# A change to a kernel

A Trainium2 kernel in raw Bass. Each change is traced through the code before it is run; then its result is given, and at the end why.

## The inputs

The reference program's inputs, by name, type and shape:

~~~text
dense_ctx: float32 [512, 16]
ids: int32 [512, 39]
tbl_0: float32 [125000, 16]
tbl_1: float32 [1000, 16]
tbl_2: float32 [1250, 16]
tbl_3: float32 [12500, 16]
tbl_4: float32 [1250, 16]
tbl_5: float32 [1000, 16]
tbl_6: float32 [125000, 16]
tbl_7: float32 [1250, 16]
tbl_8: float32 [1000, 16]
tbl_9: float32 [1000, 16]
tbl_10: float32 [1000, 16]
tbl_11: float32 [12500, 16]
tbl_12: float32 [125000, 16]
tbl_13: float32 [12500, 16]
tbl_14: float32 [1250, 16]
tbl_15: float32 [125000, 16]
tbl_16: float32 [12500, 16]
tbl_17: float32 [1250, 16]
tbl_18: float32 [1250, 16]
tbl_19: float32 [125000, 16]
tbl_20: float32 [1250, 16]
tbl_21: float32 [1250, 16]
tbl_22: float32 [12500, 16]
tbl_23: float32 [1000, 16]
tbl_24: float32 [12500, 16]
tbl_25: float32 [125000, 16]
tbl_26: float32 [1250, 16]
tbl_27: float32 [125000, 16]
tbl_28: float32 [12500, 16]
tbl_29: float32 [125000, 16]
tbl_30: float32 [125000, 16]
tbl_31: float32 [1250, 16]
tbl_32: float32 [1000, 16]
tbl_33: float32 [125000, 16]
tbl_34: float32 [1000, 16]
tbl_35: float32 [125000, 16]
tbl_36: float32 [12500, 16]
tbl_37: float32 [1250, 16]
tbl_38: float32 [12500, 16]
W_top1: float32 [272, 512]
b_top1: float32 [512]
W_top2: float32 [512, 256]
b_top2: float32 [256]
W_top3: float32 [256, 1]
L0_rec_W0: float32 [1521, 128]
L0_rec_W1: float32 [4992, 128]
~~~

## The kernel

This version passes the check below. Parts that the changes do not touch are left out, as marked.

~~~python
from contextlib import ExitStack
import concourse.bass as bass
import concourse.mybir as mybir
import numpy as np
F = 39
D = 16
B = 512
O = 128
P = 128
TILES = B // P
PARTS = 3
R = PARTS * F
PAIRS = F * (F + 1) // 2
PT = 7
REST_T = PT - 1
REST_LO = slice(64, 64 + F)
SELECTS = 3
# ... lines 18 to 20 left out
CH = 512
CB = CH // D
CPT = P // CB
CHUNKS = TILES * CPT
SUBS = CH // P
SB = P // D
GW = F + 1
# ... lines 28 to 30 left out
B_RING = 2
DIRECT = [[1, 3, 5], [], [], []]
WHOLE = 3
Z_LAG = 2
Z_RING = 6
F_RING = 3
RING = LAG + 2
assert RING == PT
LOOK_P = 125
LOOK_CUT = 112
LOOK_MAX = 1250
LOOKS = [19, 19, 8, 8]
# ... lines 43 to 55 stand in the diff
GPC = len(G_AT)
GS = SUBS // GPC
HB = SB // 2
# ... lines 59 to 69 stand in the diff
MLP_AT = STEPS + LAG
ZS_AT = [112, 114]
HID1, HID2, DC = 512, 256, 16
H1T, H2T = HID1 // P, HID2 // P
CTX_CHUNK = 6
# ... lines 75 to 80 stand in the diff
SPLITS = [sum(not direct(q) for q in range(s)) for s in range(STEPS)]
DIRECT_STEPS = [s for s in range(STEPS) if direct(s)]
# ... lines 83 to 89 stand in the diff
    ACT, ALU = mybir.ActivationFunctionType, mybir.AluOpType
    rows_of = [tables[f].shape[0] for f in order]
    small = sum(n <= LOOK_MAX for n in rows_of)
# ... lines 93 to 102 left out
    look_banks = [(0, LOOK_SPLIT), (LOOK_SPLIT, small)]
    ids_groups = [[(lo, min(lo + IDS_GROUP, n)) for lo in range(0, n, IDS_GROUP)] for n in LOOKS]
    ids_jobs = [(t, j) for j in range(2) for t in range(2)] + [(t, j) for t in range(2) for j in range(2, len(ids_groups[0]))]
# ... lines 106 to 111 stand in the diff
        assert all(LOOKS[t] == LOOKS[late[0]] for t in late)
        looks.append((late, 0, LOOKS[late[0]]))
    look_class = [0, 1, 0][:len(looks)]
    embeds = [sum(len(banks) for banks in ((0, 0), (0, 0), *((0,) if LOOKS[q] else () for q in range(2, TILES)))[:t + 1])
              for t in range(TILES)]
    look_blocks = [class_blocks[k] for k in look_class]
    first_match = [sum(look_blocks[:j]) for j in range(len(looks) + 1)]
    split_no = {}
    for bt in range(TILES):
# ... lines 121 to 123 left out
    with ctx:
        def sb(name, shape, dt=f32):
            return ctx.enter_context(nc.sbuf_tensor(name, shape, dt))
        def bank(name):
# ... lines 128 to 134 stand in the diff
        feat_bytes = feat_mem.bitcast(u8).rearrange("p (s c w) -> p s c w", s=2, w=4)
        rest = sb("rest", [P, F * D])
        rest_top = rest[:, :].bitcast(bf16).rearrange("p (m d h) -> p m d h", d=D, h=2)
        parts = sb("parts", [P, D, PARTS, F], bf16)
        ctx_whole = sb("ctx_whole", [CTX_ROWS, 2, B])
        xs = sb("xs", [R, 2, P, D], bf16)
        factors = sb("factors", [P, F_RING, 2, CH])
        sel = sb("sel", [R, SELECTS + 2, P], bf16)
        id_half = sb("id_half", [P, P], f16)
        id16 = sb("id16", [P, P], bf16)
        id32 = sb("id32", [P, P])
        z = sb("z", [P, Z_RING, CH])
        z_hi = sb("z_hi", [P, RING, CH], f32r)
        z_lo = sb("z_lo", [P, RING, CH], f32r)
# ... lines 149 to 155 left out
        line = sb("line", [P, 2, D, GW])
        diag = sb("diag", [P, 2, CPT * SUBS, HB, GW])
        g = sb("g", [O, 2, GW, P])
        w1_sb = sb("w1_sb", [O, F, O])
        z1 = sb("z1", [O, B])
        z2 = sb("z2", [O, B])
        dt_sb = sb("dt_sb", [CTX_ROWS, B], f32r)
        direct_z = sb("direct_z", [P, WHOLE, CH])
        wt1_sb = sb("wt1_sb", [P, 2, HID1])
        wt1_hi = sb("wt1_hi", [P, 2, HID1], f32r)
        wt1c_sb = sb("wt1c_sb", [CTX_ROWS, HID1], f32r)
        wt2_sb = sb("wt2_sb", [P, H1T, HID2])
# ... lines 168 to 181 left out
        h1_lo = [z_lo[:, 5, 0:early], w0_halves[1], w0_halves[2], w0_halves[3]]
        y_sb = sb("y_sb", [1, B])
        numbers = sb("numbers", [P, sum(class_blocks) + 2])
# ... lines 185 to 191 stand in the diff
            taken[home] = at + size
            assert at + size <= homes[home].shape[1]
            return homes[home][:, at:at + size]
        table, table_top, table_bytes = [], [], []
        for (lo, hi), c in zip(classes, class_blocks):
# ... lines 197 to 199 left out
            table_top.append(mem.bitcast(bf16).rearrange("p (k n c d h) -> p k n c d h", k=PARTS, n=hi - lo, d=D, h=2))
        ids_half = lodge("g", TILES * (small + 1) // 2).bitcast(f16)[:, 0:TILES * small].rearrange("p (t f) -> p t f", t=TILES)
        look_words = [len(ts) * (hi - lo) * P // 2 for ts, lo, hi in looks]
# ... lines 203 to 212 stand in the diff
        b_bank = [bank(f"b_bank{j}") for j in range(B_RING)]
        l1_bank = [bank(f"l1_bank{j}") for j in range(2)]
        turn_bank = bank("turn_bank")
        g_bank = ctx.enter_context(nc.psum_tensor("g_bank", [P, 2, 512], f32))
# ... lines 217 to 224 stand in the diff
        table_in = [sem(f"table_in{k}") for k in range(len(classes))]
        table_split = sem("table_split")
        ids_cast = sem("ids_cast")
        ids_turned = sem("ids_turned")
        ids_taken = sem("ids_taken")
# ... lines 230 to 235 stand in the diff
        mlp_in = sem("mlp_in")
        gathered = {key: sem(f"gathered{key[0]}_{key[1]}") for key in split_no}
# ... lines 238 to 241 left out
        zero_src = sem("zero_src")
        rest1 = sem("rest1")
        rest2 = sem("rest2")
        kept = sem("kept")
        turn_filled = [sem(f"turn_filled{k}") for k in range(4)]
        turn_taken = [sem(f"turn_taken{k}") for k in range(4)]
        chunk0_taken = sem("chunk0_taken")
        lined = sem("lined")
        line_out = [sem(f"line_out{j}") for j in range(TILES)]
# ... lines 251 to 253 left out
        zeroed = sem("zeroed")
# ... lines 255 to 277 left out
        y_out = sem("y_out")
        block = ctx.enter_context(nc.Block())
# ... lines 280 to 285 stand in the diff
                        fills[0].append(("x", bt + 1, k))
            if (i := chunk_at(s, FILL_B)) is not None and (i + 1) % CPT:
                fills[0].append(("b", i + 1, 0))
# ... lines 289 to 294 left out
        fill = {job: (k, n) for k, jobs in enumerate(fills) for n, job in enumerate(jobs)}
        def after(sems, *job):
            k, n = fill[job]
# ... lines 298 to 325 stand in the diff
        def _(sp):
            def bring_table(k):
                for lo, hi in ((0, LOOK_CUT), (LOOK_CUT, LOOK_P)):
                    sp.dma_start(table[k][lo:hi, 0, :], small_tables[k][lo:hi, :]).then_inc(table_in[k], 16)
            sp.dma_start(ids_sb[:], ids).then_inc(ids_in, 16)
            sp.dma_start(id_half[:], ident_half).then_inc(turner_in, 16)
            sp.dma_start(numbers[:], row_numbers).then_inc(numbers_in, 16)
            bring_table(0)
            for k in range(1, len(classes)):
                bring_table(k)
            sp.dma_start(id16[:], ident16).then_inc(consts_in, 16)
            sp.dma_start(id32[:], ident32).then_inc(consts_in, 16)
            sp.dma_start(sel[:], select).then_inc(consts_in, 16)
            sp.dma_start(w0p[:], w0_pair.rearrange("t p o -> p t o")).then_inc(w0_in, 16)
            sp.dma_start(w0m, w0_mirror.rearrange("t p o -> p t o")).then_inc(w0_in, 16)
            def spread_lines(bt):
                sp.wait_ge(lined, line_pieces[bt + 1])
                sp.dma_start(lines[bt], line[:, bt % 2, :, :]).then_inc(line_out[bt], 16)
                sp.wait_ge(line_out[bt], 16)
                if bt >= 2:
                    sp.wait_ge(g_summed, CPT * GPC * (bt - 1))
# ... lines 347 to 369 stand in the diff
                    sp.dma_start(wt3_sb[:], wt3).then_inc(mlp_in, 16)
                    sp.dma_start(bt1_sb[:], bt1).then_inc(mlp_in, 16)
                    sp.dma_start(bt2_sb[:], bt2).then_inc(mlp_in, 16)
            sp.wait_ge(y_copied, 2)
            sp.dma_start(out.rearrange("b o -> o b"), y_sb[:]).then_inc(y_out, 16)
            sp.wait_ge(y_out, 16)
        @block.scalar
        def _(act):
# ... lines 378 to 386 stand in the diff
                if i >= F_RING:
                    act.wait_ge(product, PT * (i - F_RING + 1))
                k = fill[name, i, 0][0]
                nc.scalar.activation(factors[:, i % F_RING, "ab".index(name), :], turn_banks[k],
                                     ACT.Copy).then_inc(turn_taken[k], 1)
            def keep_line(bt, k):
                lo, hi = groups[bt][k]
# ... lines 394 to 401 stand in the diff
                lo, hi = ids_groups[t][j]
                act.wait_ge(ids_turned, job + 1)
                k = next(k for k, look in enumerate(looks) if t in look[0] and look[1] <= lo < look[2])
                nc.scalar.activation(ids16[k][:, looks[k][0].index(t), lo - looks[k][1]:hi - looks[k][1], :],
                                     ids_banks[job % len(ids_banks)][0:LOOK_P, 0:(hi - lo) * P].rearrange(
                                         "p (n b) -> p n b", b=P),
                                     ACT.Copy).then_inc(ids_taken, 1)
            def split_table(k, first, end):
                act.wait_ge(table_in[k], 32)
                nc.scalar.activation(table_top[k][:, 1:PARTS, :, first:end, :, 1].rearrange("p k n c d -> p k n (c d)"),
                                     table_bytes[k][:, 0:2, :, first * D:end * D], ACT.Copy).then_inc(table_split, 1)
            def embed(t):
                if t < 2:
                    act.wait_ge(looked_up, first_match[2])
                    banks = look_banks
# ... lines 417 to 423 stand in the diff
                    nc.scalar.activation(feat_top[:, t % 2, lo:hi, :, 1], found[:, :, 0, :], ACT.Copy)
                    nc.scalar.activation(
                        feat_bytes[:, t % 2, lo * D:hi * D, 0:2].rearrange("p (n d) w -> p n w d", d=D),
# ... lines 427 to 447 stand in the diff
            for job in range(ids_done[0], ids_done[1]):
                take_ids(job)
            split_table(1, 0, HALF_B)
# ... lines 451 to 478 stand in the diff
                at = SPLITS[s] % Z_RING
                act.wait_ge(product, s + 1)
                if s >= RING:
                    act.wait_ge(l1_used, s - RING + 1)
                nc.scalar.activation(z_hi[:, s % RING, :], z[:, at, :], ACT.Copy).then_inc(rounded, 1)
            def take_g(j):
# ... lines 485 to 490 left out
                nc.scalar.activation(to.rearrange("p m (k q) -> p m k q", k=2),
                                     g_bank[:, :, 0:GS * HB * GW].rearrange("p k (q m) -> p m k q", m=GW),
                                     ACT.Copy).then_inc(g_copied, 1)
# ... lines 494 to 498 left out
            def take_xit(i):
# ... lines 500 to 502 left out
                nc.scalar.activation(xit[:, i % 2, :], l1_bank[i % 2][:], ACT.Copy).then_inc(xit_copied, 1)
            def relu(m, k):
                lo, hi = GATE[m:m + 2]
                if m == 0 and k == 0:
                    act.wait_ge(mlp_in, 16 * 5)
                    act.wait_ge(s2_done, TILES - 1)
# ... lines 509 to 512 left out
            for s in range(LAST):
                bt, v = divmod(s, SPT)
                if s == CTX_AT:
                    act.wait_ge(ctx_in, 16 * 6)
                    nc.scalar.activation(dt_sb[:], ctx_whole[:, 0, :], ACT.Copy).then_inc(ctx_rounded, 1)
# ... lines 518 to 523 stand in the diff
                if bt + 1 < TILES:
                    for k, at in enumerate(SPLIT_AT[bt + 1]):
# ... lines 526 to 533 left out
                if s == TOP_AT[0]:
                    act.wait_ge(mlp_in, 16 * 5)
                    nc.scalar.activation(wt1_hi[:], wt1_sb[:], ACT.Copy).then_inc(top_rounded, 1)
                for j, (at, part) in enumerate(zip(ZS_AT, (z1, z2))):
                    if s == at:
                        act.wait_ge(z_copied, 2 * (TILES - 2) + 1 + j)
# ... lines 540 to 563 left out
                if s >= MLP_AT and (s - MLP_AT) % 2 == 0 and (s - MLP_AT) // 2 < H1T + H2T:
# ... lines 565 to 568 left out
                    if k < H1T:
                        act.wait_ge(mlp_act, k + 1)
                        nc.scalar.activation(h1_hi[k], h1[:, k, 0:early], ACT.Copy).then_inc(h1_rounded, 1)
            for k in range(H1T + H2T):
# ... lines 573 to 598 stand in the diff
                t, lo, hi = looks[k]
                first_number = sum(class_blocks[:look_class[k]])
                for c in range(first, end):
                    if c == 0:
                        dve.wait_ge(ids_taken, ids_done[k])
                    if k == 2 and c == 0:
                        dve.wait_ge(looked_up, first_match[1])
                    if c >= match_ring[k]:
                        dve.wait_ge(looked_up, first_match[k] + c - match_ring[k] + 1)
                    nc.vector.tensor_scalar(one_hot[k][c % match_ring[k]].rearrange("p t n b -> p (t n b)"),
                                            ids16[k].rearrange("p t n b -> p (t n b)"),
                                            numbers[0:LOOK_P, first_number + c:first_number + c + 1], None,
                                            ALU.is_equal).then_inc(matched, 1)
            def split_w0():
# ... lines 613 to 617 left out
                dve.wait_ge(w0_summed, 2)
# ... lines 619 to 640 stand in the diff
            nc.vector.tensor_copy(factors[:, 0, 1, :], b_bank[1][:]).then_inc(turn_taken[3], 1)
            def multiply(s):
# ... lines 643 to 654 left out
                if u < 2:
                    dve.wait_ge(*after(turn_taken, "ab"[u], i, 0))
# ... lines 657 to 663 left out
            def rest_z(s):
# ... lines 665 to 669 left out
                low, rows = (z_lo, slice(0, P)) if s % PT != REST_T else (z_hi, REST_LO)
                nc.vector.tensor_sub(low[rows, s % RING, :], z[rows, SPLITS[s] % Z_RING, :],
                                     z_hi[rows, s % RING, :].bitcast(f32)).then_inc(remainder, 1)
            def copy_pooled(bt):
                dve.wait_ge(g_copied, CPT * GPC * (bt + 1))
                if bt == 0:
                    dve.wait_ge(zeroed, 4)
                nc.vector.tensor_copy(z1[:, bt * P:(bt + 1) * P], g[:, bt % 2, F, :]).then_inc(z_copied, 1)
            def copy_z(bt):
                dve.wait_ge(s2_done, bt + 1)
                nc.vector.tensor_copy(z2[:, bt * P:(bt + 1) * P], s2_bank[:, 0:P]).then_inc(z_copied, 1)
# ... lines 681 to 691 stand in the diff
                    dve.wait_ge(ctx_rounded, 2)
                    for j, (part, lo) in enumerate([(dt_sb, 32), (wt1c_sb, 64)]):
# ... lines 694 to 733 left out
        def _(pe):
            def turn_ids(job):
# ... lines 736 to 739 left out
                for n in range(lo, hi):
                    last = nc.tensor.matmul(ids_banks[job % len(ids_banks)][0:LOOK_P, (n - lo) * P:(n - lo + 1) * P],
# ... lines 742 to 744 left out
            def look_up(k, first, end):
                ts, lo, hi = looks[k]
                for c in range(first, end):
                    pe.wait_ge(matched, first_match[k] + c + 1)
                    for j, t in enumerate(ts):
                        banks = look_banks if t < 2 else [(0, LOOKS[t])]
                        for n in range(lo, hi):
                            bank = next(x for x, b in enumerate(banks) if b[0] <= n < b[1])
                            at = (n - banks[bank][0]) * PARTS * D
                            last = nc.tensor.matmul(looked_banks[t][bank][:, at:at + PARTS * D],
                                                    one_hot[k][c % match_ring[k]][:, j, n - lo, :],
                                                    table_top[look_class[k]][:, :, n - lo, c, :, 1],
                                                    start=(t, bank) not in opened,
                                                    stop=c == look_blocks[k] - 1 and n == banks[bank][1] - 1)
                            opened.add((t, bank))
                    last.then_inc(looked_up, 1)
            def turn_free(*job):
                k, n = fill[job]
                if n:
# ... lines 764 to 773 stand in the diff
                                               id16[:])
                last.then_inc(turn_filled[fill["x", bt, k][0]], 1)
            def features_there(i):
# ... lines 777 to 782 stand in the diff
            def columns(bt, c):
                return xs[:, bt % 2, c * CB:(c + 1) * CB, :].rearrange("p b d -> p (b d)")
            def fill_factor(name, i):
# ... lines 786 to 788 left out
                nc.tensor.matmul(turn_banks[k], sel[:, SELECTS + "ab".index(name), :], columns(i // CPT, i % CPT),
                                 start=True, stop=True).then_inc(turn_filled[k], 1)
# ... lines 791 to 822 left out
            def turn_xi(i):
                pe.wait_ge(xi_copied, i + 1)
                for r in range(SUBS):
                    last = nc.tensor.transpose(l1_bank[i % 2][:, r * P:(r + 1) * P], xi[:, r * P:(r + 1) * P], id32[:])
                last.then_inc(xi_turned, 1)
            def g_block(j):
# ... lines 829 to 839 left out
                for q in range(GS):
                    r = n * GS + q
                    for h in range(2):
                        rows = slice(h * P // 2, (h + 1) * P // 2)
# ... lines 844 to 872 left out
            def split_mlp2(k):
                o = mlp_bank[H1T + k][:, 0:early]
                h = slice(k * P, (k + 1) * P)
                for kk in range(H1T):
# ... lines 877 to 882 left out
                    last = nc.tensor.matmul(o, wt2_lo[:, kk, h], h1_hi[kk], start=False, stop=kk == H1T - 1)
# ... lines 884 to 895 left out
            def mlp2(m, k):
                lo, hi = GATE[m:m + 2]
                for kk in range(H1T):
                    if k == 0:
                        pe.wait_ge(mlp_act, (H1T + H2T) * m + kk + 1)
                    last = nc.tensor.matmul(mlp_bank[H1T + k][:, 0:hi - lo], wt2_sb[:, kk, k * P:(k + 1) * P],
                                            h1[:, kk, lo:hi], start=kk == 0, stop=kk == H1T - 1)
                last.then_inc(mlp_mm, 1)
            def mlp3(m):
# ... lines 905 to 907 left out
                for k in range(H2T):
                    pe.wait_ge(mlp_act, (H1T + H2T) * m + H1T + k + 1)
                    last = nc.tensor.matmul(l1_bank[1][0:1, lo:hi], wt3_sb[:, k:k + 1], h2[:, k, lo:hi],
                                            start=k == 0, stop=k == H2T - 1)
                last.then_inc(mlp_mm, 1)
            def keep_warm(n, bank):
                for _ in range(n):
                    nc.tensor.matmul(bank[:], sel[:, 0, :], sel[:, 0:4, :].rearrange("p q c -> p (q c)"),
                                     start=True, stop=True)
# ... lines 917 to 933 left out
            look_up(1, 3, HALF_B)
# ... lines 935 to 950 stand in the diff
            for s in range(LAST):
                bt, v = divmod(s, SPT)
# ... lines 953 to 958 stand in the diff
                            turn_x(bt + 1, k)
# ... lines 960 to 967 left out
                if (i := chunk_at(s, FILL_B)) is not None and (i + 1) % CPT:
                    fill_factor("b", i + 1)
# ... lines 970 to 976 stand in the diff
                    fill_factor("a", CPT * (bt + 1))
                if bt + 1 < TILES and v == B_AT[bt + 1]:
# ... lines 979 to 1003 left out
def _factors():
    rows = [None] * P
    base_at = [list(range(F)), [*range(F, REST_LO.start), *range(REST_LO.stop, P)], list(range(REST_LO.start, REST_LO.stop))]
    second = np.zeros(P, bool)
    for k, base in enumerate(BASES):
# ... lines 1009 to 1012 left out
        rows[p] = [(n + x) % F for x in CHAIN]
    factors = np.full((SELECTS + 2, P), -1)
# ... lines 1015 to 1025 left out
    for at in base_at:
# ... lines 1027 to 1040 left out
def kernel(**inputs):
# ... lines 1042 to 1045 left out
    rows = [a[f"tbl_{f}"].shape[0] for f in range(F)]
    order = sorted(range(F), key=lambda f: rows[f])
    factors, pairs, second = _factors()
    w0 = a["L0_rec_W0"]
    w0_pair = np.zeros((PT, P, O), w0.dtype)
    w0_mirror = np.zeros((PT, P, O), w0.dtype)
    for t, p in zip(*np.nonzero(pairs[:, :, 1] >= 0)):
        n, m = (order[x] for x in pairs[t, p])
        w0_pair[t, p] = w0[n * F + m]
        if n != m:
            w0_mirror[t, p] = w0[m * F + n]
    small = [n for n in sorted(rows) if n <= LOOK_MAX]
    assert all(n % LOOK_P == 0 for n in small)
    blocks = sorted({n // LOOK_P for n in small})
    row_numbers = np.zeros((P, sum(blocks) + 2), np.float32)
# ... lines 1061 to 1068 stand in the diff
        "w1": a["L0_rec_W1"],
        "wt1": a["W_top1"],
# ... lines 1071 to 1078 left out
        "ident32": np.eye(P, dtype=np.float32),
    }
# ... lines 1081 to 1091 stand in the diff
    build(nc, tables=tables, small_tables=small_tables, order=order, lines=lines, out=out, **aps)
    y = run_bass_kernel_spmd(nc, [arrays], core_ids=[0]).results[0]["y"]
    return y[np.argsort(_batches())]
~~~

## The check

Each version is built for the chip and then run in the instruction-level simulator with its race detector on. The run must end, and the outputs must be finite and agree with the reference within bounds. A version can fail by a data race, a semaphore race, a deadlock, NaN or inf, wrong values, a read of memory that it has not written, or a refusal by the build. The simulator fills memory that was never written with NaN and refuses most reads of bytes that still belong to an earlier tile.

## Change 1, to the kernel above

~~~diff
--- before.py
+++ after.py
@@ -43,13 +43,19 @@
 LOOK_SPLIT = 9
 HALF_B = 5
 IDS_GROUP = 4
-CUTS = [[19, 34], [26, 33], [22, 31], [22, 31]]
+CUTS = [[19], [26, 33], [22, 31], [22, 31]]
 FREE_FIRST = 8
-WARM = (6, 3, 2)
+WARM = (9, 2)
+HALF = P // 2
 BETWEEN, BETWEEN_FROM = 2, 13
-PACED_FROM = 26
+PACED_FROM = 33
 PACE = (7, 8)
 W1_PIECES = 3
+W1_EARLY = 2
+UNPACK_AT = 5
+TURN_AT = 8
+LOOK_LAG = 1
+ZERO_AT = [2, 12, 16]
 COPY_XI = PT - 1 + LAG
 TURN_XI = COPY_XI + 2
 G_AT = [TURN_XI + 2, TURN_XI + 5]
@@ -59,11 +65,11 @@
 FILL_A = 4
 FILL_B = 3
 EMBED_AT = [10, SPT + 2]
-SPLIT_AT = [[], [8, 14, 19], [9, 16, 22], [9, 16, 22]]
-LINE_AT = [[1, 2, 3], [10, 16, 21], [11, 18, 24], [11, 18, 24]]
-X_AT = [[], [21, 22], [23, 24], [23, 24]]
-A_AT = [0, 24, 25, 25]
-B_AT = [0, 25, 26, 26]
+SPLIT_AT = [[], [10, 16, 21], [9, 16, 22], [9, 16, 22]]
+LINE_AT = [[1, 2, 7], [12, 18, 23], [11, 18, 24], [11, 18, 24]]
+X_AT = [[], [23, 24], [23, 24], [23, 24]]
+A_AT = [0, 25, 25, 25]
+B_AT = [0, 26, 26, 26]
 S2_AT = SPT - PT + G_AT[-1] + 1
 S2_STEPS = [SPT - 2] * (TILES - 2) + [16]
 TOP_AT = [64, 92, 113, 120, 121]
@@ -75,6 +81,7 @@
 CTX_AT = 9 * PT
 CTX_ROWS = 96
 XJ = 2
+X_LAST = [2, 1, 1, 1]
 LAST = MLP_AT + 2 * (H1T + H2T)
 def direct(s):
     return s % PT in DIRECT[s // (CPT * PT)]
@@ -83,7 +90,7 @@
 def chunk_at(s, offset):
     i, rest = divmod(s - offset, PT)
     return i if rest == 0 and 0 <= i < CHUNKS else None
-def build(nc, ids, row_numbers, small_tables, tables, order, dense_t, w0_pair, w0_mirror, w1,
+def build(nc, ids, row_numbers, small_tables, tables, merged, order, dense_t, w0_pair, w0_mirror, w1,
           wt1, bt1, wt2, bt2, wt3, select, ident_half, ident16, ident32, lines, out):
     f32, bf16, f16, f32r, i32, u8 = (mybir.dt.float32, mybir.dt.bfloat16, mybir.dt.float16, mybir.dt.float32r,
                                      mybir.dt.int32, mybir.dt.uint8)
@@ -106,6 +113,11 @@
     ids_jobs += [(t, j) for t in range(2, TILES) for j in range(len(ids_groups[t]))]
     ids_done = [4, 2 * len(ids_groups[0]), len(ids_jobs)]
     groups = [list(zip([0] + cuts, cuts + [F])) for cuts in CUTS]
+    packed = (F - small) // 2
+    assert F == small + 2 * packed and LOOKS[0] == CUTS[0][0] == small
+    rows_at = {(bt, k): slice(0, P) for bt in range(TILES) for k in range(len(groups[bt]))}
+    groups[0] = [(small, F), (0, small), (small, F)]
+    rows_at.update({(0, 0): slice(0, HALF), (0, 1): slice(0, P), (0, 2): slice(HALF, P)})
     looks = [((0, 1), *classes[0]), ((0, 1), *classes[1])]
     late = tuple(t for t in range(2, TILES) if LOOKS[t])
     if late:
@@ -128,7 +140,11 @@
             return ctx.enter_context(nc.psum_tensor(name, [P, 512], f32))
         def sem(name):
             return ctx.enter_context(nc.semaphore(name))
-        ids_sb = sb("ids_sb", [P, TILES, F], i32)
+        merged_at = 2 * packed * TILES
+        ids_sb = sb("ids_sb", [P, TILES * small + 2 * merged_at], i32)
+        small_ids = ids_sb[:, 0:TILES * small].rearrange("p (t f) -> p t f", f=small)
+        merged_ids = ids_sb[:, TILES * small:TILES * small + merged_at]
+        first_rows = ids_sb[:, TILES * small + merged_at:TILES * small + 2 * merged_at]
         feat = sb("feat", [P, 2, F * D])
         feat_mem = feat[:, :, :].rearrange("p s c -> p (s c)")
         feat_top = feat_mem.bitcast(bf16).rearrange("p (s m d h) -> p s m d h", s=2, d=D, h=2)
@@ -185,7 +201,9 @@
         g_mem = g[:, :, :, :].rearrange("p s m b -> p (s m b)")
         homes = {"g": g_mem, "factors": factors[:, :, :, :].rearrange("p i k c -> p (i k c)"),
                  "w1": w1_sb[:, :, :].rearrange("p m o -> p (m o)"), "z": z[:, :, :].rearrange("p k c -> p (k c)"),
-                 "wt1": wt1_sb[:, :, :].rearrange("p k h -> p (k h)"), "wt2": wt2_sb[:, :, :].rearrange("p k h -> p (k h)")}
+                 "wt1": wt1_sb[:, :, :].rearrange("p k h -> p (k h)"), "wt2": wt2_sb[:, :, :].rearrange("p k h -> p (k h)"),
+                 "diag": diag[:, :, :, :, :].rearrange("p i r b m -> p (i r b m)"),
+                 "direct_z": direct_z[:, :, :].rearrange("p k c -> p (k c)")}
         taken = {}
         def lodge(home, size):
             at = taken.get(home, 0)
@@ -203,10 +221,11 @@
         ids16 = [lodge(home, words)[0:LOOK_P].bitcast(mybir.dt.int16).rearrange("p (t n b) -> p t n b", t=len(look[0]), b=P)
                  for home, words, look in zip(("g", "factors", "wt1"), look_words, looks)]
         one_hot_mem = [[lodge(home, look_words[k]) for home in names]
-                       for k, names in enumerate((("z", "z", "wt2", "z"), ("w1", "w1", "w1", "factors")))]
+                       for k, names in enumerate((("z", "z", "wt2", "z", "diag", "diag", "diag", "diag"),
+                                                 ("w1", "w1", "w1", "factors", "direct_z")))]
         for words in look_words[2:]:
-            one_hot_mem.append([homes[home][:, at:at + words] for home in ("z", "wt2")
-                                for at in range(0, homes[home].shape[1] - words + 1, words)][:look_blocks[2]])
+            half = homes["diag"].shape[1] // 2
+            one_hot_mem.append([homes["wt2"][:, 0:words]] + [homes["diag"][:, half + c * words:half + (c + 1) * words] for c in range(2)])
         match_ring = [len(mem) for mem in one_hot_mem]
         one_hot = [[mem[0:LOOK_P].bitcast(bf16).rearrange("p (t n b) -> p t n b", t=len(ts), b=P)
                     for mem in one_hot_mem[k]] for k, (ts, lo, hi) in enumerate(looks)]
@@ -217,8 +236,8 @@
         g_banks = [g_bank[:, h, :] for h in range(2)]
         s2_bank = bank("s2_bank")
         turn_banks = [turn_bank[:], g_banks[1], l1_bank[1][:], b_bank[1][:]]
-        ids_banks = [turn_bank[:], g_banks[1], g_banks[0], s2_bank[:]]
-        looked_banks = [[b[:] for b in b_bank], [b[:] for b in l1_bank], [g_banks[0]], [s2_bank[:]]]
+        ids_banks = [turn_bank[:], g_banks[1], l1_bank[0][:], l1_bank[1][:]]
+        looked_banks = [[b[:] for b in b_bank], [g_banks[0], s2_bank[:]], [g_banks[0]], [s2_bank[:]]]
         ids_in = sem("ids_in")
         turner_in = sem("turner_in")
         numbers_in = sem("numbers_in")
@@ -230,6 +249,8 @@
         matched = sem("matched")
         looked_up = sem("looked_up")
         embedded = sem("embedded")
+        ids_based = sem("ids_based")
+        unpacked = sem("unpacked")
         consts_in = sem("consts_in")
         w0_in = sem("w0_in")
         w1_in = sem("w1_in")
@@ -280,6 +301,8 @@
         fills = [[("x", 0, 0)], [("x", 0, 1)], [("a", 0, 0)], [("b", 0, 0)]]
         for s in range(STEPS):
             bt, v = divmod(s, SPT)
+            if s == TURN_AT:
+                fills[0].append(("x", 0, 2))
             if bt + 1 < TILES:
                 for k, at in enumerate(X_AT[bt + 1]):
                     if v == at:
@@ -298,28 +321,48 @@
             return sems[k], n + 1
         def turn_bank_of(*job):
             return turn_banks[fill[job][0]]
+        def turned_half(k):
+            columns = turn_bank_of("x", 0, k)[0:R, :].bitcast(bf16)
+            if k < XJ:
+                columns = columns[:, 0:D // XJ * HALF]
+            return columns.rearrange("p (d b) -> p b d", b=HALF)
         line_pieces = [sum(len(groups[b]) for b in range(t)) for t in range(TILES + 1)]
         MLP_MM = H1T + H2T + 1
         mlp_bank = [*b_bank, l1_bank[0], s2_bank, *b_bank]
         @block.gpsimd
         def _(pool):
             pool.wait_ge(ids_in, 16)
+            pool.wait_ge(ids_based, 1)
+            def row_of(bt, n):
+                if n < small:
+                    return small_ids[:, bt, n:n + 1]
+                at = 2 * packed * bt + n - small
+                return merged_ids[:, at:at + 1]
             sent = 0
-            for bt in range(TILES):
+            for h, first in enumerate((small, small + packed)):
+                for j in range(packed):
+                    if sent >= FREE_FIRST:
+                        pool.wait_ge(looked_up, sent - FREE_FIRST + 1)
+                    nc.gpsimd.indirect_dma_start(
+                        feat[:, h, (first + j) * D:(first + j + 1) * D], None, merged,
+                        bass.IndirectOffsetOnAxis(merged_ids[:, h * packed + j:h * packed + j + 1], 0)
+                    ).then_inc(gathered[0, 2 * h], 16)
+                    sent += 1
+            for bt in range(1, TILES):
                 if bt >= 2:
-                    pool.wait_ge(*after(turn_filled, "x", bt - 2, XJ - 1))
+                    pool.wait_ge(*after(turn_filled, "x", bt - 2, X_LAST[bt - 2]))
                     pool.wait_ge(lined, line_pieces[bt - 1])
                 for k, (lo, hi) in enumerate(groups[bt]):
                     for n in range(max(lo, LOOKS[bt]), hi):
-                        if bt == 0 and sent >= FREE_FIRST:
-                            pool.wait_ge(looked_up, sent - FREE_FIRST + 1)
-                        if bt and sent < PACED_FROM:
-                            pool.wait_ge(looked_up, BETWEEN * (sent - BETWEEN_FROM))
-                        if bt and sent >= PACED_FROM:
+                        if bt == 1 and n == small + packed:
+                            pool.wait_ge(unpacked, 3)
+                        if sent < PACED_FROM:
+                            pool.wait_ge(looked_up, min(BETWEEN * (sent - BETWEEN_FROM), first_match[2]))
+                        else:
                             pool.wait_ge(l1_used, (sent - PACED_FROM) * PACE[0] // PACE[1] + 1)
                         nc.gpsimd.indirect_dma_start(
                             feat[:, bt % 2, n * D:(n + 1) * D], None, tables[order[n]],
-                            bass.IndirectOffsetOnAxis(ids_sb[:, bt, n:n + 1], 0)
+                            bass.IndirectOffsetOnAxis(row_of(bt, n), 0)
                         ).then_inc(gathered[bt, k], 16)
                         sent += 1
         @block.sync
@@ -347,23 +390,27 @@
                 for b in range(SB):
                     sp.dma_start(diag[b * D:(b + 1) * D, bt % 2, :, b % HB, :],
                                  lines[bt, b::SB].rearrange("r d m -> d r m")).then_inc(diag_in[bt % 2], 16)
-            sp.wait_ge(zeroed, 4)
+            def bring_w1(piece):
+                m = slice(piece * F // W1_PIECES, (piece + 1) * F // W1_PIECES)
+                sp.dma_start(w1_sb[:, m, :], w1.rearrange("(m n) o -> n m o", n=O)[:, m, :]).then_inc(w1_in, 16)
+            sp.wait_ge(looked_up, first_match[2])
+            for piece in range(W1_EARLY):
+                bring_w1(piece)
             sp.wait_ge(ones_set, 1)
             for i in range(CHUNKS):
                 if i:
                     sp.wait_ge(l1_used, PT * (i - 1) + 1)
                 if i % CPT == 0:
+                    if i < 2 * CPT:
+                        sp.wait_ge(zeroed, 2 * (i // CPT + 1))
                     spread_lines(i // CPT)
                 if i == CTX_CHUNK:
                     sp.wait_ge(ctx_zeroed, 1)
                     for lo in range(0, CTX_ROWS, 32):
                         sp.dma_start(ctx_whole[lo:lo + DC, 0, :], dense_t).then_inc(ctx_in, 16)
                         sp.dma_start(ctx_whole[lo:lo + DC, 1, :], wt1[2 * P:2 * P + DC, :]).then_inc(ctx_in, 16)
-                if i < W1_PIECES:
-                    if i == 0:
-                        sp.wait_ge(looked_up, first_match[-1])
-                    m = slice(i * F // W1_PIECES, (i + 1) * F // W1_PIECES)
-                    sp.dma_start(w1_sb[:, m, :], w1.rearrange("(m n) o -> n m o", n=O)[:, m, :]).then_inc(w1_in, 16)
+                if 1 <= i <= W1_PIECES - W1_EARLY:
+                    bring_w1(W1_EARLY + i - 1)
                 if i == W1_PIECES:
                     sp.dma_start(wt1_sb[:], wt1[0:2 * P, :].rearrange("(k p) h -> p k h", p=P)).then_inc(mlp_in, 16)
                     sp.dma_start(wt2_sb[:], wt2.rearrange("(k p) h -> p k h", p=P)).then_inc(mlp_in, 16)
@@ -378,9 +425,17 @@
             def take_x(bt, k, first=0, signal=None):
                 end = CB if signal else P
                 act.wait_ge(*after(turn_filled, "x", bt, k))
+                if bt == 0:
+                    act_x = turned_half(k)
+                    if k < XJ:
+                        end = min(end, HALF)
+                else:
+                    act_x = turn_bank_of("x", bt, k)[0:R, :].bitcast(bf16).rearrange("p (d b) -> p b d", b=P)
+                base = HALF if bt == 0 and k == XJ else 0
+                ds = slice(0, D) if bt == 0 and k == XJ else slice(k * D // XJ, (k + 1) * D // XJ)
                 nc.scalar.activation(
-                    xs[:, bt % 2, first:end, k * D // XJ:(k + 1) * D // XJ],
-                    turn_bank_of("x", bt, k)[0:R, :].bitcast(bf16).rearrange("p (d b) -> p b d", b=P)[:, first:end, :],
+                    xs[:, bt % 2, base + first:end, ds],
+                    act_x[:, first:end - base, :],
                     ACT.Copy).then_inc(signal or turn_taken[fill["x", bt, k][0]], 1)
             def take_factor(name, i):
                 act.wait_ge(*after(turn_filled, name, i, 0))
@@ -394,8 +449,9 @@
                 if bt >= 2:
                     act.wait_ge(line_out[bt - 2], 16)
                 act.wait_ge(rest1, split_no[bt, k] + 1)
-                nc.scalar.activation(line[:, bt % 2, :, lo:hi],
-                                     feat[:, bt % 2, lo * D:hi * D].rearrange("p (m d) -> p d m", d=D),
+                rows = rows_at[bt, k]
+                nc.scalar.activation(line[rows, bt % 2, :, lo:hi],
+                                     feat[rows, bt % 2, lo * D:hi * D].rearrange("p (m d) -> p d m", d=D),
                                      ACT.Copy).then_inc(lined, 1)
             def take_ids(job):
                 t, j = ids_jobs[job]
@@ -417,7 +473,7 @@
                 else:
                     act.wait_ge(looked_up, first_match[-1])
                     banks = [(0, LOOKS[t])]
-                    act.wait_ge(*after(turn_filled, "x", t - 2, XJ - 1))
+                    act.wait_ge(*after(turn_filled, "x", t - 2, X_LAST[t - 2]))
                     act.wait_ge(lined, line_pieces[t - 1])
                 for bank, (lo, hi) in enumerate(banks):
                     found = looked_banks[t][bank][:, 0:(hi - lo) * PARTS * D].rearrange("p (n k d) -> p n k d", k=PARTS, d=D)
@@ -427,21 +483,25 @@
                         found[:, :, 1:PARTS, :], ACT.Copy).then_inc(embedded, 1)
             def keep_top(bt, k):
                 lo, hi = groups[bt][k]
+                rows = rows_at[bt, k]
                 if lo < LOOKS[bt]:
                     act.wait_ge(embedded, embeds[bt])
-                if hi > LOOKS[bt]:
+                if bt == 0 and lo >= LOOKS[bt]:
+                    act.wait_ge(unpacked, 1 if k == 0 else 3)
+                elif hi > LOOKS[bt]:
                     act.wait_ge(gathered[bt, k], 16 * (hi - max(lo, LOOKS[bt])))
                 if bt:
-                    act.wait_ge(*after(turn_filled, "x", bt - 1, XJ - 1))
-                nc.scalar.activation(parts[:, :, 0, lo:hi], feat_top[:, bt % 2, lo:hi, :, 1].rearrange("p m d -> p d m"),
+                    act.wait_ge(*after(turn_filled, "x", bt - 1, X_LAST[bt - 1]))
+                nc.scalar.activation(parts[rows, :, 0, lo:hi], feat_top[rows, bt % 2, lo:hi, :, 1].rearrange("p m d -> p d m"),
                                      ACT.Copy).then_inc(kept, 1)
             def keep_next(bt, k):
                 lo, hi = groups[bt][k]
+                rows = rows_at[bt, k]
                 act.wait_ge(rest1, split_no[bt, k] + 1)
-                nc.scalar.activation(parts[:, :, 1, lo:hi], rest_top[:, lo:hi, :, 1].rearrange("p m d -> p d m"),
+                nc.scalar.activation(parts[rows, :, 1, lo:hi], rest_top[rows, lo:hi, :, 1].rearrange("p m d -> p d m"),
                                      ACT.Copy).then_inc(kept, 1)
             act.wait_ge(ids_in, 16)
-            nc.scalar.activation(ids_half, ids_sb[:, :, 0:small], ACT.Copy).then_inc(ids_cast, 1)
+            nc.scalar.activation(ids_half, small_ids, ACT.Copy).then_inc(ids_cast, 1)
             for job in range(ids_done[0]):
                 take_ids(job)
             split_table(0, 0, class_blocks[0])
@@ -451,28 +511,25 @@
             split_table(1, HALF_B, class_blocks[1])
             for job in range(ids_done[1], len(ids_jobs)):
                 take_ids(job)
-            def zero_diag(i):
-                for h in range(2):
-                    r = slice(h * CPT * SUBS // 2, (h + 1) * CPT * SUBS // 2)
-                    nc.scalar.activation(diag[:, i, r, :, :].rearrange("p r b m -> p r (b m)"),
-                                         z1[:, 0:HB * GW].unsqueeze(1).broadcast_to([P, CPT * SUBS // 2, HB * GW]),
-                                         ACT.Copy).then_inc(zeroed, 1)
-            act.wait_ge(zero_src, 1)
-            zero_diag(0)
-            zero_diag(1)
+            def zero_diag(i, h):
+                r = slice(h * CPT * SUBS // 2, (h + 1) * CPT * SUBS // 2)
+                nc.scalar.activation(diag[:, i, r, :, :].rearrange("p r b m -> p r (b m)"),
+                                     z1[:, 0:HB * GW].unsqueeze(1).broadcast_to([P, CPT * SUBS // 2, HB * GW]),
+                                     ACT.Copy).then_inc(zeroed, 1)
             act.wait_ge(w0_summed, 1)
             nc.scalar.activation(w0_hi[:], w0p[:], ACT.Copy).then_inc(w0_rounded, 1)
-            embed(0)
             keep_top(0, 0)
             keep_next(0, 0)
-            for k in range(1, len(groups[0])):
-                if k == len(groups[0]) - 1:
-                    embed(1)
-                keep_top(0, k)
-                keep_next(0, k)
+            act.wait_ge(zero_src, 1)
+            act.wait_ge(looked_up, first_match[1])
+            zero_diag(0, 0)
+            embed(0)
+            keep_top(0, 1)
+            keep_next(0, 1)
             take_x(0, 0, signal=chunk0_taken)
             take_factor("a", 0)
             take_x(0, 0, first=CB)
+            embed(1)
             def round_z(s):
                 if direct(s):
                     return
@@ -518,6 +575,13 @@
                     nc.scalar.activation(wt1c_sb[:], ctx_whole[:, 1, :], ACT.Copy).then_inc(ctx_rounded, 1)
                 if s < STEPS:
                     round_z(s)
+                if s in ZERO_AT:
+                    zero_diag(*divmod(ZERO_AT.index(s) + 1, 2))
+                if s == UNPACK_AT + 1:
+                    keep_top(0, 2)
+                    keep_next(0, 2)
+                if s == TURN_AT:
+                    take_x(0, 2)
                 for t, at in zip((2, 3), EMBED_AT):
                     if s == at and t in late:
                         embed(t)
@@ -573,26 +637,40 @@
                 relu(1, k)
         @block.vector
         def _(dve):
+            def unpack_first():
+                dve.wait_ge(gathered[0, 0], 16 * packed)
+                nc.vector.tensor_copy(feat[0:HALF, 0, (small + packed) * D:F * D],
+                                      feat[HALF:P, 0, small * D:(small + packed) * D]).then_inc(unpacked, 1)
+            def unpack_second():
+                dve.wait_ge(gathered[0, 2], 16 * packed)
+                nc.vector.tensor_copy(feat[HALF:P, 0, small * D:(small + packed) * D],
+                                      feat[HALF:P, 1, (small + packed) * D:F * D]).then_inc(unpacked, 1)
+                nc.vector.tensor_copy(feat[HALF:P, 0, (small + packed) * D:F * D],
+                                      feat[0:HALF, 1, (small + packed) * D:F * D]).then_inc(unpacked, 1)
             def rest_hi(bt, k):
                 lo, hi = groups[bt][k]
+                rows = rows_at[bt, k]
                 cols = slice(lo * D, hi * D)
                 if lo < LOOKS[bt]:
                     dve.wait_ge(embedded, embeds[bt])
-                if hi > LOOKS[bt]:
+                if bt == 0 and lo >= LOOKS[bt]:
+                    dve.wait_ge(unpacked, 1 if k == 0 else 3)
+                elif hi > LOOKS[bt]:
                     dve.wait_ge(gathered[bt, k], 16 * (hi - max(lo, LOOKS[bt])))
                 if bt:
                     dve.wait_ge(rest2, split_no[bt - 1, len(groups[bt - 1]) - 1] + 1)
                     dve.wait_ge(kept, 2 * split_no[bt, 0])
-                top = feat_top[:, bt % 2, lo:hi, :, 1].rearrange("p m d -> p (m d)")
-                nc.vector.tensor_sub(rest[:, cols], feat[:, bt % 2, cols], top).then_inc(rest1, 1)
+                top = feat_top[rows, bt % 2, lo:hi, :, 1].rearrange("p m d -> p (m d)")
+                nc.vector.tensor_sub(rest[rows, cols], feat[rows, bt % 2, cols], top).then_inc(rest1, 1)
             def rest_mid(bt, k):
                 lo, hi = groups[bt][k]
+                rows = rows_at[bt, k]
                 dve.wait_ge(rest1, split_no[bt, k] + 1)
                 if bt:
-                    dve.wait_ge(*after(turn_filled, "x", bt - 1, XJ - 1))
-                nc.vector.tensor_sub(parts[:, :, 2, lo:hi],
-                                     rest[:, lo * D:hi * D].rearrange("p (m d) -> p d m", d=D),
-                                     rest_top[:, lo:hi, :, 1].rearrange("p m d -> p d m")).then_inc(rest2, 1)
+                    dve.wait_ge(*after(turn_filled, "x", bt - 1, X_LAST[bt - 1]))
+                nc.vector.tensor_sub(parts[rows, :, 2, lo:hi],
+                                     rest[rows, lo * D:hi * D].rearrange("p (m d) -> p d m", d=D),
+                                     rest_top[rows, lo:hi, :, 1].rearrange("p m d -> p d m")).then_inc(rest2, 1)
             nc.vector.memset(z1[:, 0:SB * GW], 0.0).then_inc(zero_src, 1)
             nc.vector.memset(line[:, :, :, F:GW], 1.0).then_inc(ones_set, 1)
             def match(k, first, end):
@@ -619,22 +697,25 @@
                 dve.wait_ge(w0_split, 1)
                 nc.vector.scalar_tensor_tensor(w0_rest[:], w0_lo[:, REST_T, :].bitcast(f32), low, w0_rest[:].bitcast(f32),
                                                ALU.mult, ALU.add).then_inc(w0_split, 1)
+            dve.wait_ge(ids_in, 16)
+            nc.vector.tensor_tensor(merged_ids, merged_ids, first_rows, ALU.add).then_inc(ids_based, 1)
             dve.wait_ge(numbers_in, 16)
-            for k in range(2):
-                match(k, 0, look_blocks[k])
+            match(0, 0, look_blocks[0])
+            match(1, 0, 4)
             dve.wait_ge(w0_in, 32)
             nc.vector.tensor_add(w0p[:], w0p[:], w0m).then_inc(w0_summed, 1)
-            if late:
-                match(2, 0, look_blocks[2])
+            match(1, 4, 8)
+            unpack_first()
+            rest_hi(0, 0)
+            rest_mid(0, 0)
+            match(1, 8, look_blocks[1])
             split_w0()
-            for k in range(len(groups[0])):
-                rest_hi(0, k)
-                rest_mid(0, k)
+            rest_hi(0, 1)
+            rest_mid(0, 1)
             def take_x(first, end, signal):
                 dve.wait_ge(*after(turn_filled, "x", 0, 1))
                 nc.vector.tensor_copy(
-                    xs[:, 0, first:end, D // XJ:D],
-                    turn_bank_of("x", 0, 1)[0:R, :].bitcast(bf16).rearrange("p (d b) -> p b d", b=P)[:, first:end, :]
+                    xs[:, 0, first:end, D // XJ:D], turned_half(1)[:, first:end, :]
                 ).then_inc(signal, 1)
             take_x(0, CB, chunk0_taken)
             dve.wait_ge(*after(turn_filled, "b", 0, 0))
@@ -681,11 +762,18 @@
             for s in range(LAST):
                 bt, v = divmod(s, SPT)
                 if s == 0:
-                    dve.wait_ge(looked_up, first_match[-1])
+                    dve.wait_ge(looked_up, first_match[2])
                 if s < STEPS:
                     multiply(s)
                 if s == 0:
-                    take_x(CB, P, turn_taken[1])
+                    take_x(CB, HALF, turn_taken[1])
+                if s < look_blocks[2]:
+                    match(2, s, s + 1)
+                if s == UNPACK_AT:
+                    unpack_second()
+                    rest_hi(0, 2)
+                if s == UNPACK_AT + 1:
+                    rest_mid(0, 2)
                 if s == CTX_CHUNK * PT:
                     nc.vector.memset(ctx_whole[:], 0.0).then_inc(ctx_zeroed, 1)
                 if s == CTX_AT + 1:
@@ -764,10 +852,20 @@
                     pe.wait_ge(turn_taken[k], n)
             def turn_x(bt, k):
                 turn_free("x", bt, k)
-                if k == 0:
-                    pe.wait_ge(rest2, split_no[bt, len(groups[bt]) - 1] + 1)
-                    pe.wait_ge(kept, 2 * (split_no[bt, len(groups[bt]) - 1] + 1))
+                if k != 1:
+                    last_piece = split_no[bt, k + 1 if bt == 0 and k == 0 else len(groups[bt]) - 1]
+                    pe.wait_ge(rest2, last_piece + 1)
+                    pe.wait_ge(kept, 2 * (last_piece + 1))
                 bank16 = turn_bank_of("x", bt, k).bitcast(bf16)
+                if bt == 0:
+                    rows = slice(0, HALF) if k < XJ else slice(HALF, P)
+                    ds = range(k * D // XJ, (k + 1) * D // XJ) if k < XJ else range(D)
+                    for j, d in enumerate(ds):
+                        last = nc.tensor.transpose(bank16[0:R, j * HALF:(j + 1) * HALF],
+                                                   parts[rows, d, :, :].rearrange("p k m -> p (k m)"),
+                                                   id16[rows, rows])
+                    last.then_inc(turn_filled[fill["x", bt, k][0]], 1)
+                    return
                 for j in range(D // XJ):
                     last = nc.tensor.transpose(bank16[0:R, j * P:(j + 1) * P],
                                                parts[:, k * D // XJ + j, :, :].rearrange("p k m -> p (k m)"),
@@ -777,6 +875,8 @@
                 bt, c = divmod(i, CPT)
                 if i == 0:
                     pe.wait_ge(chunk0_taken, XJ)
+                elif i == 2:
+                    pe.wait_ge(*after(turn_taken, "x", 0, 2))
                 elif c == 0 or i == 1:
                     for k in range(XJ):
                         pe.wait_ge(*after(turn_taken, "x", bt, k))
@@ -935,16 +1035,11 @@
             pe.wait_ge(table_split, 3)
             look_up(1, HALF_B, look_blocks[1])
             pe.wait_ge(ids_taken, len(ids_jobs))
-            if late:
-                look_up(2, 0, look_blocks[2])
             pe.wait_ge(consts_in, 48)
-            pe.wait_ge(embedded, embeds[0])
-            keep_warm(WARM[0], b_bank[0])
-            pe.wait_ge(rest2, split_no[0, len(groups[0]) - 2] + 1)
-            keep_warm(WARM[1], b_bank[0])
+            keep_warm(WARM[0], l1_bank[0])
             for k in range(XJ):
                 turn_x(0, k)
-            pe.wait_ge(embedded, embeds[1])
+            pe.wait_ge(embedded, embeds[0])
             fill_factor("a", 0)
             fill_factor("b", 0)
             select(0, 0)
@@ -953,6 +1048,12 @@
                 i, u = divmod(s + LEAD, PT)
                 if i < CHUNKS and u in (0, 2, 4):
                     select(i, u // 2)
+                if 0 <= s - LOOK_LAG < look_blocks[2]:
+                    if s == LOOK_LAG:
+                        pe.wait_ge(embedded, embeds[1])
+                    look_up(2, s - LOOK_LAG, s - LOOK_LAG + 1)
+                if s == TURN_AT:
+                    turn_x(0, 2)
                 if bt + 1 < TILES:
                     for k, at in enumerate(X_AT[bt + 1]):
                         if v == at:
@@ -970,7 +1071,7 @@
                 if (i := chunk_at(s, FILL_A)) is not None and (i + 1) % CPT:
                     fill_factor("a", i + 1)
                 if s < LAG:
-                    keep_warm(WARM[2], l1_bank[0])
+                    keep_warm(WARM[1], l1_bank[0])
                 if LAG <= s < STEPS + LAG:
                     layer1(s - LAG)
                 if bt + 1 < TILES and v == A_AT[bt + 1]:
@@ -1061,8 +1162,20 @@
     row_numbers[0:LOOK_P, 0:sum(blocks)] = np.concatenate(
         [np.arange(LOOK_P * c).reshape(LOOK_P, c) for c in blocks], axis=1)
     row_numbers[:, sum(blocks)], row_numbers[:, sum(blocks) + 1] = ~second, second
+    ids = a["ids"][:, order].reshape(TILES, P, F)
+    large = order[len(small):]
+    packed = len(large) // 2
+    near, far = ids[0, :, len(small):len(small) + packed], ids[0, :, len(small) + packed:]
+    starts = np.cumsum([0] + [rows[f] for f in large])[:-1].astype(ids.dtype)
+    near_rows, far_rows = (np.broadcast_to(x, (P // 2, packed)) for x in (starts[:packed], starts[packed:]))
     arrays = {
-        "ids": np.ascontiguousarray(a["ids"][:, order].reshape(TILES, P, F).transpose(1, 0, 2)),
+        "ids": np.concatenate([
+            ids[:, :, :len(small)].transpose(1, 0, 2).reshape(P, -1),
+            np.concatenate([near[:HALF], far[:HALF]]), np.concatenate([far[HALF:], near[HALF:]]),
+            ids[1:, :, len(small):].transpose(1, 0, 2).reshape(P, -1),
+            np.concatenate([near_rows, far_rows]), np.concatenate([far_rows, near_rows]),
+            np.tile(starts, (P, TILES - 1))], axis=1),
+        "merged": np.concatenate([a[f"tbl_{f}"] for f in large]),
         "dense_t": np.ascontiguousarray(a["dense_ctx"][_batches()].T),
         "w0_pair": w0_pair,
         "w0_mirror": w0_mirror,
@@ -1081,11 +1194,12 @@
     for k, c in enumerate(blocks):
         arrays[f"small_{k}"] = np.concatenate([a[f"tbl_{f}"].reshape(LOOK_P, c * D) for f in order
                                                if rows[f] == LOOK_P * c], axis=1)
-    arrays.update({f"tbl_{f}": a[f"tbl_{f}"] for f in range(F)})
+    arrays.update({f"tbl_{f}": a[f"tbl_{f}"] for f in order[:len(small)]})
     nc = bacc.Bacc("TRN2", target_bir_lowering=False, num_devices=1)
     aps = {k: nc.dram_tensor(k, v.shape, mybir.dt.from_np(v.dtype), kind="ExternalInput").ap()
            for k, v in arrays.items()}
-    tables = [aps.pop(f"tbl_{f}") for f in range(F)]
+    tables = {f: aps.pop(f"tbl_{f}") for f in order[:len(small)]}
+    tables.update({f: aps["merged"] for f in large})
     small_tables = [aps.pop(f"small_{k}") for k in range(len(blocks))]
     lines = nc.dram_tensor("lines", (TILES, P, D, GW), mybir.dt.float32, kind="Internal").ap()
     out = nc.dram_tensor("y", (B, 1), mybir.dt.float32, kind="ExternalOutput").ap()
~~~

### Trace

1. Hunks in order.
- Constants: CUTS[0] is one cut, WARM, PACED_FROM 33, W1_EARLY, UNPACK_AT 5, TURN_AT 8, LOOK_LAG 1, ZERO_AT; tile 1's SPLIT/LINE/X/A/B steps; X_LAST.
- `groups[0]` becomes three pieces with partition ranges; `ids_sb` goes to [128, 236].
- One-hot slots are lodged in `diag`, `direct_z`; class 2 gets three slots.
- `ids_banks` and `looked_banks[1]` swap banks; new semaphores `ids_based`, `unpacked`.
- `fills[0]` gains ("x",0,2); `turned_half`.
- Pool: 20 packed gathers, then tiles 1..3, their large tables from `merged`.
- SP: w1 pieces earlier, `zeroed` wait split.
- ACT: half-row x, line, parts; zeroing spread; embed(1) later.
- DVE: index add, unpacking, matches interleaved.
- PE: half transposes, look_up(2) inside the loop.
- Host: ids layout, merged table.

2. Index layout. TILES*small = 76, merged_at = 80, total 76+160 = 236. The host gives 76, 10, 10, 60, then 10, 10, 60 = 236. `row_of` for tile 1, n=19 gives column 20, and for tile 3, n=38 gives 79. Base rows match: near/far for the first ten, far/near for the next. The names `merged` and `tables` both reach `build`. `ids_based` orders the add before Pool. VectorE adds in fp32, exact below 2^24 by the Trainium skill's VectorE specifications; the merged row count is not added up here, so that stays a small risk.

3. Does the unpacking place the right rows? Gather h=0 fills slot 0, features 19..28: partitions 0..63 near and 64..127 far, both of samples 0..63. `unpack_first` moves the far ones to partitions 0..63, features 29..38. Gather h=1 lands in slot 1, features 29..38: far of samples 64..127 below, near above. The two copies of `unpack_second` put them right. The overwrite of `feat[64:128,0,19..28]` follows the earlier read on DVE, with `rest_mid`'s wait on `rest1` between them. Each copy has one SBUF tensor input, so differing start quadrants of source and output do not make the two-input hang condition.

4. Who overwrites slot 1 early? Tile 1's gathers start at n=19, and `pool.wait_ge(unpacked, 3)` stands at n=29, where the packed bytes begin. embed(1) writes features 0..18 only. Closed.

5. Pool pacing. `sent` 8..19 waits looked_up 1..12. `gathered[0,0]` needs sent 0..9, hence looked_up 2, reachable from match(0). sent 20..32 waits at most first_match[2]. The blocks look like 8 and 10 (eight and ten slots' worth of matches), giving 18. sent 30 waits unpacked 3, from DVE step 5, whose gathers (10..19) are already sent. sent 39 waits l1_used 6, reached at PE step 10, before split step 21. Tile 2 ends at sent 70, l1_used 33, before step 50; tile 3 at sent 101, l1_used 60, before step 78. No cycle.

6. DVE/ACT/PE prologue. ACT waits w0_summed (after match(1,0,4)), then unpacked 1. DVE reaches unpack_first after match(1,4,8), whose ring of five needs looked_up 9..11. Those need table_split, all of which ACT issues before w0_summed. embed(0) needs looked_up 18, which needs match(1,8,10) on DVE; nothing before it needs embed(0). split_w0 needs w0_rounded, and ACT issues that before keep_top(0,0). Closed.

7. `diag` as one-hot memory. Its size is 2*16*4*40 = 5120 words. Class 0 (eight features, two tiles) takes 1024 words a slot: 0..4095. zero_diag(0,0) writes 0..1279 after looked_up first_match[1], after class 0's reads. Class 2 uses wt2 and 2560..3583, 3584..4607; its first match waits looked_up first_match[1]. zero_diag(1,0) at step 12 comes after embed(2) at step 10, which waits first_match[-1]. zero_diag(0,1) at step 2 stays in 1280..2559, clear of class 2. `direct_z` has 1536 words for a slot of 1408, and DVE step 0 waits first_match[2] before products.

8. Are diag DMAs ordered after zeroing? Tile 0's lines wait zeroed 2, tile 1's wait 4. z1, the zero source, is overwritten only after zeroed 4 in copy_pooled(0). `lined` 3 now arrives at step 7, ahead of g_block at step 15. The early w1 pieces wait first_match[2], after class 1's use of w1. The later wt1 and wt2 loads at i=3 wait l1_used 15, PE step 19, past look_up(2)'s last trip at step 8 and DVE's last reading of ids16[2] at step 7.

9. Where do class 0's table and w0m live? Those lines are left out. The visible homes z, wt1 and wt2 are full and factors and w1 have little room. 3072+5280 words would fit g, which is written only after the late look-up. An alias of w0m with diag or direct_z cannot be excluded from the print; the verdict does not rest on one.

10. Class 2 ring. match c=3 at DVE step 3 waits looked_up 19, PE step 1; PE step p waits matched from DVE step p-1. So DVE s leads back to DVE s-3: no cycle. PE step 1 waits embedded 4; embed(1) stands before ACT's loop.

11. PSUM. looked_banks[1] is g0 and s2; ids jobs use turn, g1, l1_0, l1_1: disjoint. keep_warm on l1_0 follows ids_taken of every job. Tile 2 reuses g0 after embeds[1]; tile 3 keeps s2 until embed(3) at step 30, before S2_AT = 40. "b",0 goes into b_bank[1] after embedded 2. x(0,1) is in g1, another bank than the late look-up.

12. Half transposes. Input parts[64:128] is 64 by 117 with id16[64:128,64:128], starts aligned at 64. Output d takes 64 bf16 columns; sixteen make 1024, one bank exactly. Starts and lengths are even, so the skill's PSUM rule on two-slot transpose writes holds. Different row tiles in one bank: turn_bank was last written by ("a",1), and `turn_free` waits until ACT took it. Closed.

13. Is chunk 2 filled before x half 2? fill_factor("b",2) runs at PE step 10, turn_x(0,2) at 8, and `elif i == 2` waits its taking. LEAD is left out, but tiles 2 and 3 already used X_AT 24 with a first select at 28-LEAD, and select precedes turn_x within a step. That requires LEAD at most 3; select(2,0) is then at 11 or later. ACT takes ("a",1) before step 7's product, hence before ("x",0,2).

14. Counters. rest order on DVE is (0,0),(0,1),(0,2), and kept order matches. turn_x(0,0) waits rest2 2 and kept 4; turn_x(0,2) waits 3 and 6. Tile 1's keep and rest_mid wait turn_filled of ("x",0,2) through X_LAST[0]=2. Tile 2's gathers wait the same and lined 3. `rest` and `parts` of rows 64..127 written at steps 5..6 are disjoint in partitions from the earlier half transposes.

15. Weighing. No printed line leads to a failure. The riskiest new access is the class 2 one-hot in diag's second half beside its zeroing, closed by embed(2)'s `act.wait_ge(looked_up, first_match[-1])` at step 10. What remains is the unprinted aliases, where a data race would be the likeliest kind. The forecast is a pass.

Verdict before the run: it passes the check (chance of passing: 75 in 100).

### Result

The version passed the check. It also gave the right result on a Trainium2 chip.

## Why change 1 passed

A near version was refused by the build:

~~~text
AssertionError: integer add on dt.int32: both inputs are broadcast or strided along the free dim; the exact integer add streams one of them contiguously — copy one to a contiguous tile first
  line 1202, in kernel: build(nc, tables=tables, small_tables=small_tables, order=order, lines=lines, out=out, **aps)
  line 632, in build: @block.vector
  line 696, in _: nc.vector.tensor_tensor(ids_sb[:, 1:TILES, small:F], ids_sb[:, 1:TILES, small:F],
~~~

From that version to this one (the hunks that bear on the fault; 5 others are left out):

~~~diff
--- before.py
+++ after.py
@@ -141,9 +141,9 @@
         def sem(name):
             return ctx.enter_context(nc.semaphore(name))
-        ids_all = sb("ids_sb", [P, TILES * F + 6 * packed], i32)
-        ids_sb = ids_all[:, 0:TILES * F].rearrange("p (t f) -> p t f", f=F)
-        packed_at = ids_all[:, TILES * F:TILES * F + 2 * packed]
-        first_rows = ids_all[:, TILES * F + 2 * packed:TILES * F + 4 * packed]
-        table_rows = ids_all[:, TILES * F + 4 * packed:TILES * F + 6 * packed]
+        merged_at = 2 * packed * TILES
+        ids_sb = sb("ids_sb", [P, TILES * small + 2 * merged_at], i32)
+        small_ids = ids_sb[:, 0:TILES * small].rearrange("p (t f) -> p t f", f=small)
+        merged_ids = ids_sb[:, TILES * small:TILES * small + merged_at]
+        first_rows = ids_sb[:, TILES * small + merged_at:TILES * small + 2 * merged_at]
         feat = sb("feat", [P, 2, F * D])
         feat_mem = feat[:, :, :].rearrange("p s c -> p (s c)")
@@ -333,4 +334,9 @@
             pool.wait_ge(ids_in, 16)
             pool.wait_ge(ids_based, 1)
+            def row_of(bt, n):
+                if n < small:
+                    return small_ids[:, bt, n:n + 1]
+                at = 2 * packed * bt + n - small
+                return merged_ids[:, at:at + 1]
             sent = 0
             for h, first in enumerate((small, small + packed)):
@@ -340,8 +346,7 @@
                     nc.gpsimd.indirect_dma_start(
                         feat[:, h, (first + j) * D:(first + j + 1) * D], None, merged,
-                        bass.IndirectOffsetOnAxis(packed_at[:, h * packed + j:h * packed + j + 1], 0)
+                        bass.IndirectOffsetOnAxis(merged_ids[:, h * packed + j:h * packed + j + 1], 0)
                     ).then_inc(gathered[0, 2 * h], 16)
                     sent += 1
-            pool.wait_ge(ids_based, 2)
             for bt in range(1, TILES):
                 if bt >= 2:
@@ -358,5 +363,5 @@
                         nc.gpsimd.indirect_dma_start(
                             feat[:, bt % 2, n * D:(n + 1) * D], None, tables[order[n]],
-                            bass.IndirectOffsetOnAxis(ids_sb[:, bt, n:n + 1], 0)
+                            bass.IndirectOffsetOnAxis(row_of(bt, n), 0)
                         ).then_inc(gathered[bt, k], 16)
                         sent += 1
@@ -693,8 +699,5 @@
                                                ALU.mult, ALU.add).then_inc(w0_split, 1)
             dve.wait_ge(ids_in, 16)
-            nc.vector.tensor_tensor(packed_at, packed_at, first_rows, ALU.add).then_inc(ids_based, 1)
-            nc.vector.tensor_tensor(ids_sb[:, 1:TILES, small:F], ids_sb[:, 1:TILES, small:F],
-                                    table_rows.unsqueeze(1).broadcast_to([P, TILES - 1, F - small]),
-                                    ALU.add).then_inc(ids_based, 1)
+            nc.vector.tensor_tensor(merged_ids, merged_ids, first_rows, ALU.add).then_inc(ids_based, 1)
             dve.wait_ge(numbers_in, 16)
             match(0, 0, look_blocks[0])
@@ -1168,8 +1171,9 @@
     arrays = {
         "ids": np.concatenate([
-            ids.transpose(1, 0, 2).reshape(P, TILES * F),
+            ids[:, :, :len(small)].transpose(1, 0, 2).reshape(P, -1),
             np.concatenate([near[:HALF], far[:HALF]]), np.concatenate([far[HALF:], near[HALF:]]),
+            ids[1:, :, len(small):].transpose(1, 0, 2).reshape(P, -1),
             np.concatenate([near_rows, far_rows]), np.concatenate([far_rows, near_rows]),
-            np.broadcast_to(starts, (P, 2 * packed))], axis=1),
+            np.tile(starts, (P, TILES - 1))], axis=1),
         "merged": np.concatenate([a[f"tbl_{f}"] for f in large]),
         "dense_t": np.ascontiguousarray(a["dense_ctx"][_batches()].T),
~~~

The easiest place to break was the index addition. The near version added `table_rows.unsqueeze(1).broadcast_to(...)` to `ids_sb[:, 1:TILES, small:F]`. The broadcast input repeats 20 values over three tiles. The other, `ids_sb`, takes 20 of each 39 words, so it is strided between tiles. The message names exactly this: "both inputs are broadcast or strided along the free dim". It also gives the rule: the exact integer add streams one input contiguously. That rule comes from the message.

Here `nc.vector.tensor_tensor(merged_ids, merged_ids, first_rows, ALU.add)` meets it. `merged_ids` is words 76..155 of each partition and `first_rows` is words 156..235, each one run of 80. The host makes them so: `np.tile(starts, (P, TILES - 1))` writes out the 60 repeated offsets that the broadcast stood for, after 20 for the packed gathers. `row_of` follows the new layout, and `ids_based` now needs one count.

Change 1 also moves one-hot slots into `diag`. `act.wait_ge(looked_up, first_match[1])` states that `zero_diag(0, 0)` (words 0..1279) comes after class 0's reads. The order already follows from `keep_top(0, 0)`: it waits for `unpacked` 1, which DVE raises after `match(1, 4, 8)`, and that match waits for `looked_up` up to `first_match[1] + 3`. The near run stopped in the build, so it says nothing of that wait; the variant without it is not run.

The trace in hindsight. Steps 7 and 8 decided the forecast by ordering the `diag` lodging. The layout in step 2 (76 + 80 + 80 = 236) recounts correctly, but that step never asked whether an operand is contiguous. Its "VectorE adds in fp32, exact below 2^24" does not fit this instruction: the message calls it "the exact integer add", while the Trainium skill gives the engine FP32 internal compute in general. How the add is made exact is not printed. The 2^24 doubt therefore likely falls away. Step 9 guessed at homes of left-out memories. Step 13 inferred LEAD, at most 3, from the passing X_AT. Its order of ("a",1) also leans on left-out lines. The pass settles the alias doubt for the simulator, and the chip gave the right result.

To carry over. When an int32 `tensor_tensor` add on the Vector engine is introduced, check that at least one input is contiguous along the free dimension, and lay out repeated offsets on the host if neither is.
